# A change to a kernel

A Trainium2 kernel in raw Bass. Each change is traced through the code before it is run; then its result is given, and at the end why.

## The kernel

This version passes the check below. Parts that the changes do not touch are left out, as marked.

~~~python
from contextlib import ExitStack
import concourse.bass as bass
from concourse import mybir
F32 = mybir.dt.float32
BF16 = mybir.dt.bfloat16
ALU = mybir.AluOpType
ACT = mybir.ActivationFunctionType
AX = mybir.AxisListType
P = 128
LEVELS = 3
MAX_LEVELS = 2
BANK = 512
# ... lines 13 to 19 left out
HALF = 64
# ... lines 21 to 24 left out
class Batch:
    def __init__(self, c):
        self.c = c
    def __add__(self, n):
        return Batch(self.c + n)
    def times(self, f, extra=0):
        return f * self.c + extra
    def uses(self, f, extra=0, ring=2):
        return f * (self.c // ring) + extra
    @property
    def index(self):
        return self.c
    def slot(self, ring=2):
        return self.c % ring
# ... lines 39 to 41 left out
class Chain:
    def __init__(self, eng, sem):
        self.eng, self.sem, self.n = eng, sem, 0
# ... lines 45 to 52 left out
def flamingo_kernel(nc, x, ctx_in, mask, g_xattn, g_ffn, Wq, bq, Wk, bk, Wv, bv, W_gate, W_qkv, out):
    B, T, C = x.shape
    H = W_gate.shape[0]
    DX = T // H
    DF = C // H
    PT = C // P
    GROUPS = 4
    HP = H // 2
    NP = len(PAIRS)
    MAX_X = NP * (DX + 1)
    ROWS_X = MAX_X + MAX_LEVELS
    assert T == P and C == PT * P and ROWS_X <= HALF and NP * DF == MAX_ROW
    assert P // GROUPS >= 2 * DX + 2 and H == GROUPS * GROUPS
    XATTN_SCALE = float(DX) ** -0.5
    FFN_SCALE = float(DF) ** -0.5
    pairs = nc.dram_tensor("pairs", (B, 2, NP, DX, 2, HP, C), BF16).ap()
    aug_pairs = nc.dram_tensor("aug_pairs", (B, 2, NP, C), BF16).ap()
    qf_levels = nc.dram_tensor("qf_levels", (B, LEVELS, DF, H, T), BF16).ap()
    with ExitStack() as stack:
        def sb(name, shape, dt=F32):
            return stack.enter_context(nc.sbuf_tensor(name, shape, dt))
        def sem(name):
# ... lines 75 to 87 stand in the diff
        ident_bf = sb("ident_bf", [P, P], BF16)
        causal_bf = sb("causal_bf", [P, P], BF16)
        ones_row = sb("ones_row", [1, P])
        half_power = sb("half_power", [P, 1])
        first_head = sb("first_head", [P, H])
        w_rows = sb("w_rows", [P, 3, P])
        wqkv_rows = sb("wqkv_rows", [P, 3 * C // P, C])
        wgate_rows = sb("wgate_rows", [H, C])
        wT = sb("wT", [P, 3, P])
        bias_rows = sb("bias_rows", [1, 2, P])
        bias_perm = sb("bias_perm", [1, 2, P])
        bias_col = sb("bias_col", [P, 2])
        bv_all = sb("bv_all", [P, P])
        gates_in = sb("gates_in", [P, 2])
        gates = sb("gates", [P, 2])
        mask_rows = sb("mask_rows", [B * PT, P])
        mask_col = sb("mask_col", [P, B * PT])
        mask_gate = sb("mask_gate", [P, B * PT])
        mask_b = sb("mask_b", [B, C])
        aug_f = sb("aug_f", [B, 2, C])
        aug_r = sb("aug_r", [B, 2, C])
        aug_levels = sb("aug_levels", [B, 2, LEVELS, C], BF16)
        wfT = sb("wfT", [P, PT, 3 * C + H])
        xs = sb("xs", [P, B, C])
# ... lines 112 to 116 left out
        xn = sb("xn", [P, C])
# ... lines 118 to 121 left out
        v_sum = sb("v_sum", [P, PT, P])
# ... lines 123 to 126 left out
        neg_max = sb("neg_max", [P, 2, 2, HP * PT])
# ... lines 128 to 161 left out
        S = {}
        for name in (
            "weights_in bias_in gates_in bv_in maskrow_in mask_in qkv_in "
            "const_ready pool_chain dve_chain fill_ready ones_in causal_ready w_transposed w_copied "
            "wf_transposed wf_copied "
            "bias_ordered bias_mm bias_copied tanh_done aug_ready maskT_mm maskcol_ready aug_written vcols_zero vcols_ready "
            "norm_stats rstd_ready xn_ready qk_mm v_mm qk_copied v_added qk_masked qk_high qk_resid qk_mid qk_low v_ready "
            "scores_max max_taken max_split maxT_mm maxT_copied scores_exp exp_done pv_done pv_copied "
            "outT_mm attn_normed attnT_mm x_updated "
# ... lines 171 to 187 left out
        def schedule(cross_step, causal_step):
            for s in range(-4, B + 2):
                cross_step(Batch(s))
            for s in range(1, B + 1):
# ... lines 192 to 194 left out
        JOIN = B + 1
# ... lines 196 to 201 left out
        K_AHEAD = 6
        K_COL, G_COL, V_COL = C, 2 * C, 2 * C + H
        FFN_WEIGHTS = 4
        FROM_SP = 2
        def ffn_weights_due(s):
            return s.c - FFN_WEIGHTS if 0 <= s.c - FFN_WEIGHTS < 4 else None
        def live(b):
            return 0 <= b.c < B
# ... lines 210 to 216 left out
        def load_max(eng, b):
            if not live(b):
                return
            eng.wait_ge(S["maxT_copied"], b.times(1, 1))
            for par in range(2):
                first = par * HALF + MAX_X
                eng.dma_start(stacks[first:first + MAX_LEVELS, b.slot(RING), 0],
# ... lines 224 to 227 left out
        def _(sp):
# ... lines 229 to 247 left out
            for pair, level, n in K_RUNS:
                sp.dma_start(aug_pairs[:, 1, pair:pair + n], aug_levels[:, 1, level:level + 1].to_broadcast([B, n, C]))\
                    .then_inc(S["aug_written"], DMA)
            def load_inputs(b):
# ... lines 252 to 258 left out
                if b.c + 2 < B:
# ... lines 260 to 269 left out
            def load_stack(b):
# ... lines 271 to 276 left out
                for par in range(2):
                    first = par * HALF
                    sp.dma_start(stacks[first:first + NP * DX, b.slot(RING)].rearrange("p s h c -> p s (h c)"),
                                 pairs[b.index][:, :, :, par].rearrange("s n d h c -> (n d) s (h c)"))\
                        .then_inc(stack_in[b.slot(RING)], DMA)
                    first += NP * DX
                    for side in range(2):
                        sp.dma_start(stacks[first:first + NP, b.slot(RING), side],
# ... lines 285 to 343 left out
            for i in range(2):
                sp.wait_ge(levels_out[i], B // 2 * LEVEL_DMAS * DMA)
                sp.wait_ge(f_levels_out[i], B // 2 * PT * DMA)
            sp.wait_ge(S["aug_written"], 2 * LEVELS * DMA)
            sp.wait_ge(out_written, B * DMA)
        @block.gpsimd
        def _(pool):
# ... lines 351 to 357 left out
            def inverse_std(r, mv, ready, signal, b):
                pool.wait_ge(ready, b.times(1, 1))
                chain(nc.gpsimd.tensor_scalar(r, mv[:, 1:2], EPS, None, ALU.add))
                nc.gpsimd.tensor_tensor(r, r, half_power[:, :], ALU.pow).then_inc(signal, 1)
            def place_values(b):
                pool.wait_ge(S["v_added"], b.times(1, 1))
# ... lines 364 to 373 left out
                for t in range(PT):
                    for slot in range(2):
                        dst = v_cols[:, b.slot(V_RING), t, :, :].rearrange("p (r s j) x -> p r s j x", s=2, j=GROUPS)
                        src = v_sum[:, t, :].rearrange("p (r s j d) -> p r s j d", s=2, j=GROUPS, d=DX)
# ... lines 378 to 391 left out
            def cross_step(s):
# ... lines 393 to 396 left out
                for new in entering(s):
                    levels = qk_levels[:, new.slot()]
                    pool.wait_ge(S["qk_copied"], new.times(2, 2))
# ... lines 400 to 422 left out
            def causal_step(s):
# ... lines 424 to 443 left out
                if live(before):
                    pool.wait_ge(S["f_y_ready"], before.times(1, 1))
                    nc.gpsimd.tensor_tensor(xs[:, before.index, :], y_f[:, :], xs[:, before.index, :], ALU.add)\
# ... lines 447 to 449 left out
        def _(pe):
# ... lines 451 to 453 left out
            for n in range(3):
                last = nc.tensor.transpose(psum[:, BANK_A, n * P:(n + 1) * P], w_rows[:, n, :], ident[:, :])
            last.then_inc(S["w_transposed"], 1)
            pe.wait_ge(S["bias_ordered"], 2)
            for n in range(2):
                last = mm(psum[:, BANK_B, n:n + 1], bias_perm[0:1, n, :], ones_row[0:1, 0:1], start=True, stop=True)
            last.then_inc(S["bias_mm"], 1)
            pe.wait_ge(S["w_copied"], 3)
            def turn_mask():
                pe.wait_ge(S["maskrow_in"], DMA)
                nc.tensor.transpose(psum[:, bank_max[0], 0:B * PT], mask_rows[:, :], ident[0:B * PT, 0:B * PT])\
                    .then_inc(S["maskT_mm"], 1)
            def project_k(b, turned):
                if live(turned):
                    pe.wait_ge(S["maxT_copied"], turned.times(1, 1))
                pe.wait_ge(in_loaded[b.slot(RING)], b.uses(2 * DMA, 2 * DMA, RING))
                reached(pe, S["v_added"], b, 1)
                mm(psum[:, BANK_C, C:2 * C], wT[:, 1, :], ctx[:, b.slot(RING), :], start=True, stop=True)\
                    .then_inc(S["qk_mm"], 1)
            def project_q(b, turned):
                pe.wait_ge(S["xn_ready"], b.times(1, 1))
                if turned:
                    pe.wait_ge(S["maxT_copied"], turned.times(1, 1))
# ... lines 477 to 484 stand in the diff
                last.then_inc(S["v_mm"], 1)
            def max_free(b, h):
                if h == 0:
                    pe.wait_ge(stack_in[b.slot(RING)], b.uses(STACK_DMAS * DMA, STACK_DMAS * DMA, RING))
                reached(pe, S["max_taken"], b, H, h + 1 - len(bank_max))
            def max_scores(b, h, t):
                first = h % 2 * HALF
                last = mm(psum[:, bank_max[b.times(H, h) % len(bank_max)], t * C:(t + 1) * C],
                          stacks[first:first + MAX_X, b.slot(RING), 0, h // 2, t * P:(t + 1) * P],
# ... lines 494 to 504 stand in the diff
                                    max_levels[:, :, :, :].rearrange("p r l x -> p (r l x)"),
                                    ident_bf[:, :]).then_inc(S["maxT_mm"], 1)
            def exp_free(b, h):
                if h == 0:
                    if b.c == 0:
                        pe.wait_ge(S["ones_in"], 2 * DMA)
                    pe.wait_ge(max_in[b.slot()], b.uses(2 * DMA, 2 * DMA))
                reached(pe, S["exp_done"], b, H, h - 1)
            def exp_scores(b, h, t):
                first = h % 2 * HALF
                last = mm(psum[:, bank_exp[h % 2], t * C:(t + 1) * C],
                          stacks[first:first + ROWS_X, b.slot(RING), 1, h // 2, t * P:(t + 1) * P],
                          stacks[first:first + ROWS_X, b.slot(RING), 0, h // 2, :], start=True, stop=True)
                if t == PT - 1:
                    last.then_inc(S["scores_exp"], 1)
            def value_product(b, quad, t):
                region = quad // 2
                if t == 0:
                    pe.wait_ge(S["exp_done"], b.times(H, GROUPS * (quad + 1)))
                    if quad == 0:
                        pe.wait_ge(S["v_ready"], b.times(1, 1))
                        reached(pe, S["pv_copied"], b, 1)
                for j in range(GROUPS):
                    last = mm(psum[j * 32:(j + 1) * 32, BANK_PV, region * C:(region + 1) * C],
                              v_cols[:, b.slot(V_RING), t, GROUPS * quad + j, :],
                              probs[:, quad % 2, j, t * C:(t + 1) * C],
                              start=(quad % 2 == 0 and t == 0), stop=(quad % 2 == 1 and t == PT - 1),
                              skip_group_check=True)
                if t == PT - 1:
                    last.then_inc(S["pv_done"], 1)
# ... lines 535 to 540 stand in the diff
                        last = nc.tensor.transpose(psum[:, bank_outputs(b), n * P:(n + 1) * P],
                                                   pv_out[:, r * C + t * P:r * C + (t + 1) * P], ident[:, :])
# ... lines 543 to 548 stand in the diff
                    last = nc.tensor.transpose(psum[:, bank_back(b), t * P:(t + 1) * P], attn_t[:, t, :], ident[:, :])
                last.then_inc(S["attnT_mm"], 1)
            def turn_ffn_weights(s, part):
# ... lines 552 to 569 stand in the diff
                    b, e = lagged(s, h, LAG, H)
                    quad, j = divmod(e, GROUPS)
                    if live(nxt):
                        max_free(nxt, h)
                    if live(b):
                        exp_free(b, e)
                    for t in range(PT):
                        if live(nxt):
                            max_scores(nxt, h, t)
                        if live(b):
                            exp_scores(b, e, t)
                    if j % 2:
                        b, q = (b + -1, GROUPS - 1) if quad == 0 else (b, quad - 1)
                        if live(b):
# ... lines 584 to 615 stand in the diff
                        f_project_kg(Batch(0))
                    if at == (-2, 4):
                        f_turn_x(Batch(1))
                    if at == (-2, 7):
                        f_project_q(Batch(1))
                    if at == (-2, 11):
                        f_turn_k(Batch(0))
                    if at == (-2, 13):
                        f_project_kg(Batch(1))
                        f_project_v(Batch(1))
                    if at in ((-1, 1), (-1, 3), (-1, 5), (-1, 7)):
                        f_max_scores(Batch(0), h // 2)
                    if at == (-1, 6):
                        f_turn_x(Batch(2))
                    if at == (-1, 9):
                        f_project_q(Batch(2))
                    if at == (-1, 10):
                        f_turn_max(Batch(0))
                    if at == (-1, 11):
                        f_project_kg(Batch(2))
# ... lines 636 to 643 left out
            def bank_turn_x(b):
                return BANK_C if b.c == 0 else BANK_B
            def f_turn_x(b):
                pe.wait_ge(S["f_xn"], b.times(1, 1))
                if b.c == 0:
                    pe.wait_ge(S["maxT_copied"], B - 1)
# ... lines 650 to 652 left out
            def f_project_kg(b):
                reached(pe, S["f_k_selected"], b, 1)
                pe.wait_ge(S["f_xnT"], b.times(1, 1))
                for c in range(PT):
                    last = mm(psum[:, BANK_A, 0:C + H], xnT[:, c, :], wfT[:, c, K_COL:K_COL + C + H],
                              start=(c == 0), stop=(c == PT - 1))
                last.then_inc(S["f_kg_mm"], 1)
            def f_project_v(b):
                pe.wait_ge(S["f_q_copied"], b.times(1, 1))
                for c in range(PT):
                    last = mm(psum[:, BANK_C, C:2 * C], xnT[:, c, :], wfT[:, c, V_COL:V_COL + C],
                              start=(c == 0), stop=(c == PT - 1))
                last.then_inc(S["f_v_mm"], 1)
            def f_project_q(b):
                pe.wait_ge(S["f_xnT"], b.times(1, 1))
                reached(pe, S["f_v_selected"], b, 1)
                if b.c < 2:
                    pe.wait_ge(S["maxT_copied"], B - 1 + b.c)
                for t in range(PT):
                    for c in range(PT):
                        last = mm(psum[:, BANK_C, t * T:(t + 1) * T], wfT[:, c, t * P:(t + 1) * P], xnT[:, c, :],
# ... lines 674 to 681 left out
            def f_max_scores(b, n):
# ... lines 683 to 685 left out
                if n == (0 if b.c < 1 else 1):
                    reached(pe, S["f_maxT_copied"], b, 1)
                    if b.c == 1:
                        pe.wait_ge(S["x_updated"], B - 1)
# ... lines 690 to 711 left out
            def f_value_product(b):
                pe.wait_ge(S["f_masked"], b.times(4, 4))
                if b.c == 0:
                    pe.wait_ge(S["attn_normed"], B)
# ... lines 716 to 719 left out
            def f_turn_outputs(b):
                pe.wait_ge(S["f_pv_copied"], b.times(1, 1))
                for j in range(GROUPS):
                    last = nc.tensor.transpose(psum[:, BANK_B, j * P:(j + 1) * P], pvf_out[:, j * T:(j + 1) * T],
                                               ident[:, :])
                last.then_inc(S["f_outT_mm"], 1)
            def f_units(s):
                before, nxt, new = s + -1, s + 1, s + 3
                for n in range(4):
                    if live(s):
                        f_exp_scores(s, n)
                    if live(nxt):
                        f_max_scores(nxt, n)
                    if n == 0 and s.c == 0:
                        turn_outputs(Batch(B - 1))
                    if n == 2 and live(new):
                        f_turn_x(new)
            def f_after_units(s):
                before, nxt, nxt2, new = s + -1, s + 1, s + 2, s + 3
# ... lines 739 to 744 left out
                if live(nxt):
                    f_turn_max(nxt)
# ... lines 747 to 752 left out
                if live(new):
                    f_project_v(new)
            def causal_step(s):
                f_units(s)
                f_after_units(s)
            schedule(cross_step, causal_step)
        @block.scalar
        def _(act):
            def copy(dst, src, bias=0.0, scale=1.0, function=ACT.Copy):
                return nc.scalar.activation(dst, src, function, bias=bias, scale=scale)
            for n, w in enumerate((Wq, Wk, Wv)):
                act.dma_start(w_rows[:, n, :], w).then_inc(S["weights_in"], DMA)
            for n, v in enumerate((bq, bk)):
                act.dma_start(bias_rows[:, n, :], v.rearrange("(a n) -> a n", a=1)).then_inc(S["bias_in"], DMA)
            act.wait_ge(S["bias_in"], 2 * DMA)
            for n, scale in enumerate((XATTN_SCALE, 1.0)):
                copy(bias_perm[:, n, :].rearrange("a (d r h) -> a d r h", r=2, h=HP),
                     bias_rows[:, n, :].rearrange("a (h r d) -> a d r h", r=2, d=DX), scale=scale).then_inc(S["bias_ordered"], 1)
            act.wait_ge(S["bias_mm"], 1)
            for n in range(2):
# ... lines 773 to 778 stand in the diff
                        last = b + -1
                        act.wait_ge(max_in[last.slot()], last.uses(2 * DMA, 2 * DMA))
                    copy(max_rows[:, :], psum[0:MAX_LEVELS * H * PT, BANK_C, 0:P // 2].bitcast(BF16))\
                        .then_inc(S["maxT_copied"], 1)
                def copy_ffn_weights(part):
                    act.wait_ge(S["wf_transposed"], part + 1)
# ... lines 785 to 800 stand in the diff
                        act.wait_ge(S["bias_copied"], 2)
                    act.wait_ge(S["qk_mm"], b.times(2, 2 if b.c < K_AHEAD else 2 - n))
                    if n == 1:
                        reached(act, S["qk_masked"], b, 1)
                    copy(qk_raw[:, n, :], psum[:, BANK_C, n * C:(n + 1) * C], bias=bias_col[:, n:n + 1],
                         function=ACT.Identity).then_inc(S["qk_copied"], 1)
                for h in range(H):
                    b, e = lagged(s, h, LAG, H)
                    quad, j = divmod(e, GROUPS)
                    if h == 15 and live(before):
                        act.wait_ge(S["pv_done"], before.times(4, 4))
                        copy(pv_out[:, :], psum[:, BANK_PV, :]).then_inc(S["pv_copied"], 1)
                    if live(b):
                        act.wait_ge(S["scores_exp"], b.times(H, e + 1))
                        if j == 0:
# ... lines 816 to 833 stand in the diff
                                    last = new + -2
# ... lines 835 to 846 stand in the diff
                        write_k_levels(act, Batch(0))
                    if h == 7 and s.c == -4:
                        act.wait_ge(S["maskT_mm"], 1)
                        copy(mask_col[:, :], psum[:, bank_max[0], 0:B * PT]).then_inc(S["maskcol_ready"], 1)
                    if h == 15 and s.c == -3:
# ... lines 852 to 863 stand in the diff
                    if at == (-2, 5):
                        f_copy_x(Batch(1))
                    if at == (-2, 6):
                        f_weigh_heads(Batch(0))
                    if at == (-2, 8):
                        f_copy_q(Batch(1))
                        f_high_q(Batch(1))
                    if at == (-2, 12):
                        f_copy_k(Batch(0))
                        f_mid_q(Batch(1))
                    if at == (-2, 14):
                        f_copy_logit(Batch(1))
                    if at == (-1, 2):
                        f_weigh_heads(Batch(1))
                    if at == (-1, 7):
                        f_copy_x(Batch(2))
                    if at == (-1, 10):
                        f_copy_q(Batch(2))
                        f_copy_max(Batch(0))
                        f_high_q(Batch(2))
# ... lines 884 to 890 left out
            def f_weigh_heads(b):
                act.wait_ge(S["f_logit"], b.times(1, 1))
                nc.scalar.activation(gate_e[:, :], neg_logit[:, :], ACT.Exp, bias=top_neg[:, 0:1], scale=-1.0,
                                     accum_out=gate_sum[:, 0:1]).then_inc(S["f_gate_e"], 1)
            def f_copy_x(b):
                act.wait_ge(S["f_xnT_mm"], b.times(1, 1))
                copy(xnT[:, :, :], psum[:, BANK_C if b.c == 0 else BANK_B, 0:PT * T].rearrange("p (c t) -> p c t", c=PT))\
                    .then_inc(S["f_xnT"], 1)
            def f_copy_q(b):
                act.wait_ge(S["f_q_mm"], b.times(1, 1))
                reached(act, S["f_q_low"], b, 1)
                copy(qf_f[:, :], psum[:, BANK_C, 0:PT * T]).then_inc(S["f_q_copied"], 1)
            def f_copy_logit(b):
                act.wait_ge(S["f_kg_mm"], b.times(1, 1))
                copy(neg_logit[:, :], psum[:, BANK_A, C:C + H], scale=-1.0).then_inc(S["f_logit_in"], 1)
            def f_high_q(b):
# ... lines 907 to 910 left out
                copy(qf_lev[:, 0, :], qf_f[:, :]).then_inc(S["f_q_high"], 1)
            def f_mid_q(b):
                act.wait_ge(S["f_q_resid"], b.times(1, 1))
                copy(qf_lev[:, 1, :], qf_rest[:, :]).then_inc(S["f_q_mid"], 1)
            def f_copy_max(b):
# ... lines 916 to 919 left out
                copy(maxf_rows[:, :], psum[0:MAX_LEVELS * H, bank_max_f(b, 1), 0:P // 2].bitcast(BF16))\
                    .then_inc(S["f_maxT_copied"], 1)
            def f_copy_values(b):
                act.wait_ge(S["f_pv_done"], b.times(1, 1))
                copy(pvf_out[:, :], psum[:, BANK_PV, :]).then_inc(S["f_pv_copied"], 1)
            def f_copy_k(b):
                act.wait_ge(S["f_kT_mm"], b.times(1, 1))
                copy(kf_stack[:, b.slot(RING), :], psum[0:ROWS, bank_max_f(b, 0), 0:T // 2].bitcast(BF16))\
                    .then_inc(S["f_kT"], 1)
            def causal_step(s):
                before, nxt, nxt2, new = s + -1, s + 1, s + 2, s + 3
# ... lines 931 to 941 left out
                if live(nxt):
                    f_copy_max(nxt)
# ... lines 944 to 954 left out
        def _(dve):
# ... lines 956 to 958 left out
            def copy_weights():
                dve.wait_ge(S["w_transposed"], 1)
                v.tensor_scalar(wT[:, 0, :].rearrange("p (d r h) -> p h r d", r=2, h=HP),
                                psum[:, BANK_A, 0:P].rearrange("p (h r d) -> p h r d", r=2, h=HP),
                                XATTN_SCALE, None, ALU.mult).then_inc(S["w_copied"], 1)
                v.tensor_copy(wT[:, 1, :].rearrange("p (d r h) -> p h r d", r=2, h=HP),
                              psum[:, BANK_A, P:2 * P].rearrange("p (h r d) -> p h r d", r=2, h=HP)).then_inc(S["w_copied"], 1)
                v.tensor_copy(wT[:, 2, :], psum[:, BANK_A, 2 * P:3 * P]).then_inc(S["w_copied"], 1)
# ... lines 967 to 985 left out
            def normalise(b, dst, mv, r, signal):
                v.tensor_scalar(dst[:, :], xs[:, b.index, :], mv[:, 0:1], r, ALU.subtract, ALU.mult)\
                    .then_inc(signal, 1)
            def normalise_outputs(part, b, mark=None):
                rows = psum[:, bank_outputs(b), :].rearrange("p (g j x) -> p g j x", g=2 * PT, j=GROUPS)
                if part == 0:
                    dve.wait_ge(S["outT_mm"], b.times(1, 1))
                    return chain.mark(v.reciprocal(recip[:, :].rearrange("p (g j s) -> p g j s", g=2 * PT, j=GROUPS),
                                                   rows[:, :, :, 2 * DX:2 * DX + 2]))
                chain.passed(mark)
                if part == 1:
                    return chain.mark(v.tensor_tensor(
                        recip_g[:, :].rearrange("p (t n) -> p t n", t=PT), recip[:, :].rearrange("p (t n) -> p t n", t=PT),
                        mask_gate[:, bass.ds(b.times(PT), PT)].unsqueeze(2).to_broadcast([P, PT, 2 * 8]), ALU.mult))
                dst = attn_t[:, :, :].rearrange("p t (r s j d) -> p (t r) s j d", r=2, s=2, j=GROUPS)
                scale = recip_g[:, :].rearrange("p (g j s) -> p g j s", g=2 * PT, j=GROUPS)
                for slot in range(2):
                    last = v.tensor_tensor(dst[:, :, slot, :, :], rows[:, :, :, slot * DX:(slot + 1) * DX],
                                           scale[:, :, :, slot].unsqueeze(3).to_broadcast([P, 2 * PT, GROUPS, DX]),
                                           ALU.mult)
# ... lines 1006 to 1011 stand in the diff
                                     S["max_split"], mark)
                def moments_part(part, b, mark=None):
                    i = b.slot(RING)
                    if part == 0:
                        dve.wait_ge(x_loaded[b.slot(2 * RING)], b.uses(DMA, DMA, 2 * RING))
                    return moments(part, b, stats[:, i, :], meanvar[:, i, :], S["norm_stats"], mark)
                if live(s):
                    dve.wait_ge(S["max_taken"], s.times(H, H))
                    split = split_part(0, None)
                if s.c == -4:
                    moments_part(1, Batch(0), moments_part(0, Batch(0)))
                    copy_weights()
# ... lines 1024 to 1035 stand in the diff
                    if at == (-3, 2):
                        ramp[-3].normalise_new()
                    if at == (-3, 7):
                        ramp[-3].moments_next()
                    if at == (-2, 1):
                        ramp[-2].normalise_new()
                    if at == (-2, 4):
                        ramp[-2].rank_heads()
                        ramp[-2].first_maxima()
                    if at == (-2, 6):
                        ramp[-2].maxima()
                    if at == (-2, 7):
                        ramp[-2].values()
                    if at == (-1, 0):
                        ramp[-1].enter()
                    if at == (-1, 2):
                        ramp[-1].first_maxima()
                    if at == (-1, 6):
                        ramp[-1].maxima()
                    if at == (-1, 10):
                        ramp[-1].values()
                    if at == (0, 0):
                        ramp[0].enter()
                    if at == (0, 2):
                        ramp[0].first_maxima()
                    if at == (0, 6):
                        ramp[0].maxima()
                    if at == (0, 10):
                        ramp[0].values()
                    if h in (12, 13) and s.c > -4:
# ... lines 1066 to 1076 stand in the diff
                            reached(dve, S["v_ready"], new, 1)
                            v.tensor_tensor(v_sum[:, :, :],
                                            psum[:, BANK_C, 0:PT * P].rearrange("p (t o) -> p t o", t=PT),
                                            bv_all[:, :].unsqueeze(1).to_broadcast([P, PT, P]), ALU.add)\
                                .then_inc(S["v_added"], 1)
                    if h == 3 and s.c == -4:
                        split_mask()
                        for b in moments_due(s):
                            moments_part(1, b, moments_part(0, b))
                    if h == 15 and s.c == -3:
                        v.memset(v_cols[:, 1], 0.0).then_inc(S["vcols_zero"], 1)
                    if h == 5 and s.c == -2:
                        for n in range(2, V_RING):
                            v.memset(v_cols[:, n], 0.0).then_inc(S["vcols_zero"], 1)
                    if h == 15 and s.c == -2:
                        v.memset(one_rows[:, :], 1.0).then_inc(S["fill_ready"], 1)
                    if h == 4 and s.c == -1:
# ... lines 1094 to 1105 stand in the diff
            def lay_out_k(part, mark):
                k_rows = kf_rows[:, 0:MAX_ROW].rearrange("p (g d) -> p g d", d=DF)
                kk = kv_one[:, 0, :].unsqueeze(1)
                chain.passed(mark)
                if part == 0:
                    return chain.mark(v.tensor_copy(k_rows[:, 0:3, :], kk.to_broadcast([P, 3, DF])))
                if part == 1:
                    return chain.mark(v.tensor_tensor(kf_rest[:, :, :], kk.to_broadcast([P, 2, DF]), k_rows[:, 0:2, :],
                                                      ALU.subtract))
                if part == 2:
                    return chain.mark(v.tensor_copy(k_rows[:, 3:5, :], kf_rest[:, :, :]))
                v.tensor_tensor(k_rows[:, 5, :], kf_rest[:, 0, :], k_rows[:, 3, :], ALU.subtract).then_inc(S["f_kT_in"], 1)
            def finish(part, b, mark=None):
                rows = psum[:, BANK_B, :].rearrange("p (j g x) -> p j g x", j=GROUPS, g=GROUPS)
                if part == 0:
                    dve.wait_ge(S["f_outT_mm"], b.times(1, 1))
                    return chain.mark(v.reciprocal(recip_f[:, :].rearrange("p (j g) -> p j g", j=GROUPS), rows[:, :, :, DF]))
                reached(dve, S["f_out_ready"], b, 1)
                chain.passed(mark)
                v.tensor_tensor(y_f[:, :].rearrange("p (g j d) -> p j g d", g=GROUPS, j=GROUPS), rows[:, :, :, 0:DF],
                                recip_f[:, :].rearrange("p (j g) -> p j g", j=GROUPS).unsqueeze(3)
                                .to_broadcast([P, GROUPS, GROUPS, DF]), ALU.mult).then_inc(S["f_y_ready"], 1)
            class Causal:
                def __init__(self, s):
                    self.before, self.nxt, self.nxt2, self.new, self.new2 = s + -1, s + 1, s + 2, s + 3, s + 4
                    self.head = self.recip = self.gate = self.value = None
                def reduce_max(self, n):
                    nxt = self.nxt
                    if live(nxt):
                        dve.wait_ge(S["f_scores_max"], nxt.times(4, n + 1))
                        v.tensor_reduce(out=neg_max_f[:, n * GROUPS:(n + 1) * GROUPS],
                                        in_=psum[:, bank_max_f(nxt, n), :]
                                        .rearrange("p (h t) -> p h t", h=GROUPS), op=ALU.max, axis=AX.X, negate=True)\
                            .then_inc(S["f_max_taken"], 1)
                def split_part(self, part, mark=None):
                    if live(self.nxt):
# ... lines 1142 to 1157 left out
                def top_logit(self):
                    nxt2 = self.nxt2
                    if live(nxt2):
                        dve.wait_ge(S["f_logit_in"], nxt2.times(1, 1))
                        v.tensor_reduce(out=top_neg[:, 0:1], in_=neg_logit[:, :], op=ALU.min, axis=AX.X)\
                            .then_inc(S["f_logit"], 1)
                def rank_top(self):
                    nxt2 = self.nxt2
                    if live(nxt2):
# ... lines 1167 to 1170 left out
                        self.head = chain.mark(v.tensor_reduce(out=rank_top[:, :], in_=rank[:, :], op=ALU.max, axis=AX.X))
# ... lines 1172 to 1179 left out
                def choose_value(self):
                    nxt2 = self.nxt2
                    if live(nxt2):
                        dve.wait_ge(S["f_v_mm"], nxt2.times(1, 1))
                        if nxt2.c == 0:
                            dve.wait_ge(S["maxT_copied"], B)
                        self.choose(1, psum[:, BANK_C, C:2 * C], S["f_v_selected"])
                def choose_key(self):
                    nxt2 = self.nxt2
                    if live(nxt2):
                        dve.wait_ge(S["f_kg_mm"], nxt2.times(1, 1))
                        self.choose(0, psum[:, BANK_A, 0:C], S["f_k_selected"])
                    if live(self.before):
                        self.recip = finish(0, self.before)
                    if live(nxt2):
                        dve.wait_ge(S["f_k_selected"], nxt2.times(1, 1))
                        kv = chain.mark(v.tensor_reduce(out=kv_one[:, 0, :], in_=kv_sel[:, 0], op=ALU.add, axis=AX.X))
# ... lines 1197 to 1199 left out
                def sum_values(self):
                    nxt2 = self.nxt2
                    if live(nxt2):
                        dve.wait_ge(S["f_v_selected"], nxt2.times(1, 1))
                        self.value = chain.mark(v.tensor_reduce(out=kv_one[:, 1, :], in_=kv_sel[:, 1], op=ALU.add, axis=AX.X))
# ... lines 1205 to 1217 left out
                def maxima(self):
                    nxt, nxt2 = self.nxt, self.nxt2
# ... lines 1220 to 1223 left out
                    if live(nxt):
                        dve.wait_ge(S["f_max_taken"], nxt.times(4, 4))
# ... lines 1226 to 1230 left out
                def values(self):
# ... lines 1232 to 1236 left out
            def causal_step(s):
# ... lines 1238 to 1240 left out
                step.maxima()
                step.values()
# ... lines 1243 to 1262 left out
~~~

## The check

Each version is built for the chip and then run in the instruction-level simulator with its race detector on. The run must end, and the outputs must be finite and agree with the reference within bounds. A version can fail by a data race, a semaphore race, a deadlock, NaN or inf, wrong values, a read of memory that it has not written, or a refusal by the build. The simulator fills memory that was never written with NaN and refuses most reads of bytes that still belong to an earlier tile.

## Change 1, to the kernel above

~~~diff
--- before.py
+++ after.py
@@ -75,13 +75,33 @@
             return stack.enter_context(nc.semaphore(name))
         psum = stack.enter_context(nc.psum_tensor("psum", [P, 8, BANK], F32))
         BANK_PV, BANK_A, BANK_B, BANK_C = 4, 5, 6, 7
-        bank_max = [0, BANK_A, BANK_B]
+        bank_max = [0, 1, BANK_A, BANK_B]
         BANK_D = 1
+        JOINED = B - 3
+        class Slots:
+            def __init__(self, s):
+                late = s.c - 2 >= JOINED
+                alone = s.c < 0
+                self.outputs = 1 if late else 2
+                self.scale = (3, 5) if late else (2, 2)
+                self.back = 7 if late else 10
+                self.add = 9 if late else 10
+                self.maxima = 3 if late or s.c < 2 else 5
+                self.xn = 3 if alone else 6
+                self.q = 5 if alone else 8
+                self.values = 9 if alone else 12
+                self.v_sum = 11 if alone else 14
+                self.high = 9 if alone else 10
+                self.mid = 12 if alone else 13
         def bank_max_f(b, n):
             return BANK_D if b.c >= 1 and n % 2 else 0
         def bank_outputs(b):
+            if b.c < JOINED:
+                return BANK_C
             return BANK_PV if b.c == B - 1 else BANK_D
         def bank_back(b):
+            if b.c < JOINED:
+                return BANK_C
             return BANK_B if b.c == B - 1 else BANK_D
         bank_exp = [2, 3]
         ident = sb("ident", [P, P])
@@ -477,8 +497,10 @@
                 if b.c >= K_AHEAD:
                     pe.wait_ge(S["qk_copied"], b.times(2, 1))
                 mm(psum[:, BANK_C, 0:C], wT[:, 0, :], xn[:, :], start=True, stop=True).then_inc(S["qk_mm"], 1)
-            def project_v(b):
+            def project_v(b, out_b):
                 pe.wait_ge(S["qk_copied"], b.times(2, 2))
+                if live(out_b):
+                    pe.wait_ge(S["x_updated"], out_b.times(1, 1))
                 for t in range(PT):
                     last = mm(psum[:, BANK_C, t * P:(t + 1) * P], ctx[:, b.slot(RING), t * P:(t + 1) * P], wT[:, 2, :],
                               start=True, stop=True)
@@ -494,11 +516,17 @@
                           stacks[first:first + MAX_X, b.slot(RING), 1, h // 2, :], start=True, stop=True)
                 if t == PT - 1:
                     last.then_inc(S["scores_max"], 1)
+            def bank_c_free(s):
+                pe.wait_ge(S["v_added"], min(s.c + 4, B))
+                if K_AHEAD <= s.c + 4 < B:
+                    pe.wait_ge(S["qk_copied"], 2 * (s.c + 4) + 1)
+                if ffn_weights_due(s + -1) is not None:
+                    pe.wait_ge(S["wf_copied"], min(PT * (ffn_weights_due(s + -1) + 1), 3 * PT + 1))
             def turn_max(b):
                 pe.wait_ge(S["max_split"], b.times(1, 1))
-                pe.wait_ge(S["v_added"], min(b.c + 4, B))
-                if K_AHEAD <= b.c + 4 < B:
-                    pe.wait_ge(S["qk_copied"], 2 * (b.c + 4) + 1)
+                bank_c_free(b)
+                if live(b + -2) and bank_outputs(b + -2) == BANK_C:
+                    pe.wait_ge(S["attn_normed"], b.times(1, -1))
                 if b.c == B - 1:
                     pe.wait_ge(S["f_q_copied"], 1)
                 nc.tensor.transpose(psum[0:MAX_LEVELS * H * PT, BANK_C, 0:P // 2].bitcast(BF16),
@@ -535,6 +563,10 @@
             def turn_outputs(b):
                 reached(pe, S["x_updated"], b, 1)
                 pe.wait_ge(S["pv_copied"], b.times(1, 1))
+                if bank_outputs(b) == BANK_C:
+                    bank_c_free(b + 2)
+                if bank_outputs(b) == BANK_D:
+                    pe.wait_ge(S["max_taken"], H * B)
                 for t in range(PT):
                     for r in range(2):
                         n = t * 2 + r
@@ -543,6 +575,9 @@
                 last.then_inc(S["outT_mm"], 1)
             def turn_back(b):
                 pe.wait_ge(S["attn_normed"], b.times(1, 1))
+                if bank_back(b) == BANK_C:
+                    pe.wait_ge(S["maxT_copied"], b.times(1, 3))
+                    pe.wait_ge(S["qk_copied"], 2 * min(b.c + 3 + 3, B))
                 if b.c == B - 1:
                     pe.wait_ge(S["f_xnT"], 4)
                 for t in range(PT):
@@ -552,18 +587,20 @@
                 if part == 0:
                     pe.wait_ge(S["qkv_in"], 2 * DMA)
                 pe.wait_ge(S["x_updated"], s.c - 1)
+                pe.wait_ge(S["v_added"], s.c + 5)
                 if part < 3:
                     for c in range(PT):
                         for t in range(PT):
-                            last = nc.tensor.transpose(psum[:, BANK_D, c * C + t * P:c * C + (t + 1) * P],
+                            last = nc.tensor.transpose(psum[:, BANK_C, c * C + t * P:c * C + (t + 1) * P],
                                                        wqkv_rows[:, part * PT + t, c * P:(c + 1) * P], ident[:, :])
                 else:
                     for c in range(PT):
-                        last = nc.tensor.transpose(psum[:, BANK_D, c * H:(c + 1) * H],
+                        last = nc.tensor.transpose(psum[:, BANK_C, c * H:(c + 1) * H],
                                                    wgate_rows[:, c * P:(c + 1) * P], ident[0:H, 0:H])
                 last.then_inc(S["wf_transposed"], 1)
             def cross_step(s):
                 out_b, nxt = s + -2, s + 1
+                slots = Slots(s)
                 if s.c == -1:
                     pe.wait_ge(S["maskcol_ready"], 1)
                 for h in range(H):
@@ -584,32 +621,33 @@
                             value_product(b, q, j // 2)
                     if place(s, h) == (-2, 3):
                         f_project_v(Batch(0))
-                    if h == 3 and live(s):
+                    if h == 0 and K_AHEAD <= s.c + 4 < B:
+                        if ffn_weights_due(s + -1) is not None:
+                            pe.wait_ge(S["wf_copied"], min(PT * (ffn_weights_due(s + -1) + 1), 3 * PT + 1))
+                        project_k(s + 4, Batch(-1))
+                    if h == slots.maxima and live(s):
                         turn_max(s)
-                    if h == 11 and ffn_weights_due(s) is not None:
+                    if h == 14 and ffn_weights_due(s) is not None:
                         turn_ffn_weights(s, ffn_weights_due(s))
                     for new in entering(s):
-                        if h == 5:
+                        if h == slots.q:
                             if new.c < K_AHEAD:
                                 project_k(new, s)
                             project_q(new, s if live(s) else None)
-                        if h == 9:
-                            project_v(new)
-                    if h == H - 1 and K_AHEAD <= s.c + 5 < B:
-                        project_k(s + 5, Batch(-1))
+                        if h == slots.values:
+                            project_v(new, out_b)
                     if h == 7 and s.c == -4:
                         turn_mask()
-                    if h == 1 and live(out_b) and out_b.c < B - 1:
-                        if ffn_weights_due(s + -1) is not None:
-                            pe.wait_ge(S["wf_copied"], min(PT * (ffn_weights_due(s + -1) + 1), 3 * PT + 1))
+                    if h == slots.outputs and live(out_b) and out_b.c < B - 1:
                         turn_outputs(out_b)
-                    if h == 7 and live(out_b):
+                    if h == slots.back and live(out_b):
                         turn_back(out_b)
                     at = place(s, h)
-                    if at == (-3, 6):
+                    if at == (-3, 12):
                         pe.wait_ge(S["causal_ready"], 1)
+                        pe.wait_ge(S["x_updated"], JOINED)
                         f_turn_x(Batch(0))
-                    if at == (-3, 9):
+                    if at == (-3, 14):
                         f_project_q(Batch(0))
                     if at == (-2, 2):
                         pe.wait_ge(S["max_taken"], H * B)
@@ -773,6 +811,7 @@
                 copy(bias_col[:, n:n + 1], psum[:, BANK_B, n:n + 1]).then_inc(S["bias_copied"], 1)
             def cross_step(s):
                 before = s + -1
+                slots = Slots(s)
                 def copy_max(b):
                     act.wait_ge(S["maxT_mm"], b.times(1, 1))
                     if b.c >= 1:
@@ -785,16 +824,16 @@
                     if part == 0:
                         for c in range(PT):
                             copy(wfT[:, c, 0:C].rearrange("p (d h) -> p h d", h=H),
-                                 psum[:, BANK_D, c * C:(c + 1) * C].rearrange("p (h d) -> p h d", h=H),
+                                 psum[:, BANK_C, c * C:(c + 1) * C].rearrange("p (h d) -> p h d", h=H),
                                  scale=FFN_SCALE).then_inc(S["wf_copied"], 1)
                     elif part < 3:
                         first = K_COL if part == 1 else V_COL
                         for c in range(PT):
                             copy(wfT[:, c, first:first + C].rearrange("p (d h) -> p h d", h=H),
-                                 psum[:, BANK_D, c * C:(c + 1) * C].rearrange("p (h d) -> p h d", h=H))\
+                                 psum[:, BANK_C, c * C:(c + 1) * C].rearrange("p (h d) -> p h d", h=H))\
                                 .then_inc(S["wf_copied"], 1)
                     else:
-                        copy(wfT[:, :, G_COL:G_COL + H], psum[:, BANK_D, 0:PT * H].rearrange("p (c h) -> p c h", c=PT))\
+                        copy(wfT[:, :, G_COL:G_COL + H], psum[:, BANK_C, 0:PT * H].rearrange("p (c h) -> p c h", c=PT))\
                             .then_inc(S["wf_copied"], 1)
                 def copy_projection(b, n):
                     if b.c == 0 and n == 1:
@@ -816,18 +855,18 @@
                             reached(act, S["pv_done"], b, 4, quad - 1)
                         nc.scalar.activation(probs[:, quad % 2, j, :], psum[:, bank_exp[e % 2], :], ACT.Exp)\
                             .then_inc(S["exp_done"], 1)
-                    if h == 3 and live(s):
+                    if h == slots.maxima and live(s):
                         copy_max(s)
                         if s.c < FROM_SP:
                             load_max(act, s)
-                    if h == 13 and ffn_weights_due(s) is not None:
+                    if h == 15 and ffn_weights_due(s) is not None:
                         copy_ffn_weights(ffn_weights_due(s))
                     for new in entering(s):
-                        if h == 5:
+                        if h == slots.q:
                             if new.c < K_AHEAD:
                                 copy_projection(new, 1)
                             copy_projection(new, 0)
-                        n = h - 9
+                        n = h - slots.high
                         if n in (0, 1):
                             if n == 0:
                                 if new.c >= 2:
@@ -835,12 +874,12 @@
                                     act.wait_ge(levels_out[last.slot()], last.uses(LEVEL_DMAS * DMA, LEVEL_DMAS * DMA))
                                 act.wait_ge(S["qk_masked"], new.times(1, 1))
                             copy(qk_levels[:, new.slot(), n, 0, :], qk_f[:, n, :]).then_inc(S["qk_high"], 1)
-                        n = h - 12
+                        n = h - slots.mid
                         if n in (0, 1):
                             if n == 0:
                                 act.wait_ge(S["qk_resid"], new.times(1, 1))
                             copy(qk_levels[:, new.slot(), n, 1, :], qk_rest[:, n, :]).then_inc(S["qk_mid"], 1)
-                    if h == 0 and K_AHEAD <= s.c + 4 < B:
+                    if h == 1 and K_AHEAD <= s.c + 4 < B:
                         copy_projection(s + 4, 1)
                     if h == 7 and s.c == -3:
                         act.wait_ge(S["qk_low"], 1)
@@ -852,12 +891,12 @@
                         act.wait_ge(S["gates_in"], 2 * DMA)
                         nc.scalar.activation(gates[:, :], gates_in[:, :], ACT.Tanh).then_inc(S["tanh_done"], 1)
                     at = place(s, h)
-                    if at == (-3, 7):
+                    if at == (-3, 13):
                         f_copy_x(Batch(0))
-                    if at == (-3, 10):
+                    if at == (-3, 15):
                         f_copy_q(Batch(0))
                         f_high_q(Batch(0))
-                    if at == (-3, 13):
+                    if at == (-2, 1):
                         f_mid_q(Batch(0))
                     if at == (-2, 2):
                         f_copy_logit(Batch(0))
@@ -1006,6 +1045,7 @@
                 last.then_inc(S["attn_normed"], 1)
             def cross_step(s):
                 out_b, nxt = s + -2, s + 1
+                slots = Slots(s)
                 split = stat = norm = None
                 def split_part(part, mark):
                     return split_max(part, neg_max[:, s.slot()], [max_levels[:, :, l, :] for l in range(MAX_LEVELS)],
@@ -1024,12 +1064,12 @@
                 if live(s):
                     split_part(1, split)
                 for h in range(H):
-                    if live(nxt):
+                    if h % 2 and live(nxt):
+                        first = bank_max[nxt.times(H, h - 1) % len(bank_max)]
                         dve.wait_ge(S["scores_max"], nxt.times(H, h + 1))
-                        v.tensor_reduce(out=neg_max[:, nxt.slot(), h % 2, h // 2 * PT:(h // 2 + 1) * PT],
-                                        in_=psum[:, bank_max[nxt.times(H, h) % len(bank_max)], :]
-                                        .rearrange("p (t c) -> p t c", t=PT), op=ALU.max, axis=AX.X, negate=True)\
-                            .then_inc(S["max_taken"], 1)
+                        v.tensor_reduce(out=neg_max[:, nxt.slot(), :, h // 2 * PT:(h // 2 + 1) * PT],
+                                        in_=psum[:, first:first + 2, :].rearrange("p n (t c) -> p n t c", t=PT),
+                                        op=ALU.max, axis=AX.X, negate=True).then_inc(S["max_taken"], 2)
                     at = place(s, h)
                     if at == (-4, 12):
                         ramp[-4].moments_next()
@@ -1066,11 +1106,11 @@
                         for b in moments_due(s):
                             stat = moments_part(h - 12, b, stat)
                     for new in entering(s):
-                        if h == 3:
+                        if h == slots.xn:
                             dve.wait_ge(S["rstd_ready"], new.times(1, 1))
                             reached(dve, S["qk_mm"], new, 2)
                             normalise(new, xn, meanvar[:, new.slot(RING), :], rstd[:, new.slot(RING), :], S["xn_ready"])
-                        if h == 11:
+                        if h == slots.v_sum:
                             if new.c == 0:
                                 dve.wait_ge(S["bv_in"], DMA)
                             dve.wait_ge(S["v_mm"], new.times(1, 1))
@@ -1094,12 +1134,12 @@
                         dve.wait_ge(S["maskcol_ready"], 1)
                         dve.wait_ge(S["tanh_done"], 1)
                         v.tensor_scalar(mask_gate[:, :], mask_col[:, :], gates[:, 0:1], None, ALU.mult)
-                    if h == 3 and live(out_b):
+                    if h == slots.scale[0] and live(out_b):
                         norm = normalise_outputs(0, out_b)
                         norm = normalise_outputs(1, out_b, norm)
-                    if h == 5 and live(out_b):
+                    if h == slots.scale[1] and live(out_b):
                         normalise_outputs(2, out_b, norm)
-                    if h == 9 and live(out_b):
+                    if h == slots.add and live(out_b):
                         dve.wait_ge(S["attnT_mm"], out_b.times(1, 1))
                         v.tensor_tensor(xs[:, out_b.index, :], psum[:, bank_back(out_b), 0:C], xs[:, out_b.index, :], ALU.add)\
                             .then_inc(S["x_updated"], 1)
~~~

### Trace

1. The diff, in order.
- Set-up: `bank_max` becomes `[0, 1, BANK_A, BANK_B]`, that is banks 0, 1, 5, 6. `JOINED = B - 3` and class `Slots` (the h of each task) are new. `bank_outputs` and `bank_back` give BANK_C (7) for b < B-3.
- `project_v(b, out_b)` adds a wait on `x_updated`.
- `bank_c_free` is new. `turn_max` uses it and adds a wait on `attn_normed`.
- `turn_outputs` adds waits by bank. `turn_back` adds waits on `maxT_copied` and `qk_copied`.
- `turn_ffn_weights` moves from BANK_D to BANK_C, with a wait on `v_added`.
- PE `cross_step`: `project_k` goes from h = 15 of the step before to h = 0; the other tasks follow `Slots`; `f_turn_x(Batch(0))` moves to (-3, 12) and waits on `x_updated`.
- Scalar: slots move, and the weights copy reads BANK_C.
- Vector: one reduce over two banks at odd h with `then_inc(S["max_taken"], 2)`; the normalise, v_sum and add slots move.

2. Sizes. A bank is 512 fp32 and holds PT*C, with C = PT*128, so PT = 2 and C = 256. H = 16. Does the pair read stay in two adjacent banks? `first = bank_max[nxt.times(H, h - 1) % len(bank_max)]`, where 16*nxt is 0 mod 4 and h-1 is even, so the index is 0 or 2: banks 0,1 or 5,6. The output `neg_max[:, slot, :, h//2*2 : +2]` is [P, 2, 2], which matches a reduce over c of [P, 2, 2, 256]. One PSUM input and an SBUF output suit VectorE.

3. Ring counts. `max_free` waits for `max_taken` of 16b + h + 1 - 4, taking the left-out `reached` as a wait on that product. With g = 16b + h, an odd g needs g-3, and the pair (g-5, g-4) brings the count to exactly g-3. An even g needs g-3, and the pair (g-4, g-3) brings g-2. Each bank is free before reuse, and PE at h needs only pairs ending by h-3, so the pairing cannot lock.

4. Is an increment of 2 from a VectorE instruction legal? The Trainium skill's overview says compute semaphores step by 1. No printed line shows a builder refusing 2, so this stays a small risk of H.

5. Bank 1 at the tail. `turn_outputs(B-3)` at s = B-1 writes bank 1 and waits for `max_taken` of H*B, which VectorE reaches in step B-2. That closes the overlap with the last max scores.

6. Which batch enters at step s? The K copy at step s is `copy_projection(s + 4, 1)` and needs `qk_mm` of 2(s+4)+1, so every projection of batch s+3 was issued earlier. `project_q` of s+4 needs `qk_copied` of 2(s+4)+1. Were batch s+3 to enter at step s, its Q would come after a K copy that waits for it. So batch s+4 enters at step s, which agrees with `min(s.c + 4, B)` for `v_added` at the start of step s. `entering` itself is left out.

7. Bank 7 over a middle step, s = 2 (out_b 0, new 6), on PE:
- h = 0: `project_k(6)` writes columns 256:512. It waits for `v_added` of 6, and step 1 ended with `project_v(5)`.
- h = 2: `turn_outputs(0)` writes the whole bank; `bank_c_free(2)` waits for `v_added` 6 and `qk_copied` 13, so K of 6 has been copied.
- h = 5: `turn_max(2)` writes columns 0:64 and waits for `attn_normed` of 1, so batch 0's outputs have been read.
- h = 8: `project_q(6)` writes columns 0:256 after `maxT_copied` of 3.
- h = 10: `turn_back(0)` writes columns 0:256.
- h = 12: `project_v(6)` writes columns 0:256 after `qk_copied` 14 and `x_updated` 1.

8. What holds `turn_back(0)` until ScalarE has read Q of batch 6? Its line is `pe.wait_ge(S["qk_copied"], 2 * min(b.c + 3 + 3, B))`, which is 2*6 = 12. Batches 0 to 5 bring 12, K of 6 brings 13, and the Q copy brings 14. The wait was already met before h = 2, where 13 was required. So it does not cover `copy_projection(new, 0)`, which reads `psum[:, BANK_C, 0:C]`.

9. Does another wait close it?
- `attn_normed` of 1 comes from VectorE at h = 2, and `maxT_copied` of 3 from ScalarE at h = 5. Both precede the Q copy.
- `exp_free` at PE h = 10 waits for `exp_done` up to e-1, so it covers the exp of ScalarE's h = 8. In that iteration the exp is issued before the `h == slots.q` copy, so its completion says nothing of the copy. The h = 9 exp would show the copy's issue, but it is not waited for.
- `value_product` waits on exps of an earlier quad.
- `max_free` at h = 10 needs VectorE's pair (6, 7). VectorE has waited for no Q copy by then: `slots.xn` at 6 waits on `rstd_ready` and `qk_mm` only.

Nothing orders the ScalarE read before the PE write in the same bank and columns. The PSUM page of the Trainium skill says TensorE writing while ScalarE reads one bank × quadrant is a collision, and the reader may get wrong data.

10. How often? At s = 3 the wait is 14 and Q of batch 7 brings 16. The shortfall of 2 recurs until s + 4 reaches B, where no batch enters and the last Q was ordered earlier by `project_v`. So it spans s = 2 to B-5.

11. Other places. `turn_ffn_weights` waits for `v_added` of s+5, up to 12 at s = 7. That needs B of at least 12; B is not printed. Its VectorE producer is at h = 14 and needs scores only up to h = 13, so with such a B it does not lock. Bank 7 after the weights is guarded by `wf_copied` before the call of `project_k` and in `bank_c_free`: 2, 4, 6, then 7, matching two copies per part and one for the gate.

12. `project_v(new, out_b)` waits for `x_updated` of out_b+1, from VectorE's add at h = 10. That add needs `attnT_mm` from PE h = 10, so there is no cycle, and the attnT read is ordered before V is written. With no entering batch, `turn_back`'s `maxT_copied` of b+3 covers the next step's `turn_outputs`.

13. Weighing. The missing order in `turn_back` is present on every schedule in steps 2 to B-5, and a race detector needs no unlucky timing to see it. It comes before any effect on values. The increment of 2 and the size of B are lesser doubts. The forecast is a data race on BANK_C between the Q copy and the transpose back.

Verdict before the run: it fails with a data race (chance of passing: 8 in 100).

### Result

The version failed with a data race.

~~~text
PsumBankConflict: PSUM bank conflict (core 0): PE WRITE(psum) and the earlier Activation READ(psum) both use PSUM bank 7, partitions 0-31, and nothing orders them: the earlier instruction is Activation instruction #90 and engine PE is only synchronized with Activation instructions through #89.
Prior Instruction I-5104 : ACT Activation wait:S[qk_mm]>=14 out=[dt.float32@qk_raw_set:[[512, 128], [1, 256]]] in=[dt.float32@psum_set+3584:[[4096, 128], [1, 256]], dt.float32@bias_col_set:[[2, 128], [1, 1]], 1, 0] func=ActivationFunctionType.Identity  update:S[qk_copied]++1
Current Instruction I-1650 :  PE Matmult wait:S[qk_copied]>=12 out=[dt.float32@psum_set+3584:[[4096, 128], [1, 128]]] in=[dt.float32@ident_set:[[128, 128], [1, 128]], dt.float32@attn_t_set:[[256, 128], [1, 128]]] start_tensor_calc=True stop_tensor_calc=True is_transpose=True tile_size=(128, 128) tile_position=(0, 0) 
~~~

## Trying a fix

Step 8 found this fault. The Activation read updates `qk_copied` to 14, being batch 6's Q copy on bank 7 after `qk_mm` 14; the PE transpose is `turn_back(0)`, waiting for only 12. The repair must wait for 2*(b.c + 7), capped at 2*B.

~~~diff
--- before.py
+++ after.py
@@ -578,5 +578,5 @@
                 if bank_back(b) == BANK_C:
                     pe.wait_ge(S["maxT_copied"], b.times(1, 3))
-                    pe.wait_ge(S["qk_copied"], 2 * min(b.c + 3 + 3, B))
+                    pe.wait_ge(S["qk_copied"], 2 * min(b.c + 3 + 4, B))
                 if b.c == B - 1:
                     pe.wait_ge(S["f_xnT"], 4)
~~~

At s = 2 the wait becomes 14, the count batch 6's Q copy brings, so its read ends before the transpose. PE issues that projection at h = 8, before waiting at h = 10, and ScalarE's copy needs nothing later from PE. The cap keeps the tail reachable. The main remaining risk is a hidden fault, chiefly `turn_ffn_weights` waiting for `v_added` of s+5, which reaches 12 at s = 7 and locks if B is below 12. Chance of passing: 82 in 100.

The patched version passed the check.

The run confirms that a wait of 14 removes the reported conflict and leaves none that the check finds; the patched version was not run on a chip. The patch cures the fault: the Q copy must complete before the transpose overwrites its columns. PE, whose queue is in order, now waits for that copy in h = 10; `project_v` already waited for the same count in h = 12. The feared lock did not occur, so `v_added` does reach 12 and B is at least 12. The printed code shows no other place to mend.

## Why change 1 failed

The PSUM page of the Trainium skill gives the rule: TensorE writing while ScalarE reads one bank × quadrant raises `PSUM_COLLISION` and can give the reader wrong data. Before the change `bank_back` gave BANK_D or BANK_B, so the transpose and the Q copy used separate banks. On the chip the Q copy could read wrong data if the two overlap, or read the transposed output in place of Q if the transpose lands first (not run).

The trace in hindsight. The forecast was right. Step 8 decided it, with step 9: the wait was already met, and no other wait reaches the Q copy. Step 1 is loose in one clause: `turn_ffn_weights` moves from h = 11 to a fixed h = 14, so not every other PE task follows `Slots`.

The result settles step 6, inferred because `entering` is left out: batch 6 enters in step 2. The patched version keeps the increment of 2 from step 4, so the builder accepts it there. It also keeps step 11's wait on `v_added` and completes, so that wait can be met.

Step 3 rested on the left-out `reached`, step 9 also on `lagged`. Step 10's later steps were not reported by the failing run, which names batch 6's copy alone.

To carry over. When a task moves into a PSUM bank that other tasks share, check that some wait, direct or through another engine, orders the new write after the last reader of the data before it. If a semaphore threshold is to do this, compare it with the count which that reader brings, here 14 and not 12. A wait that an earlier line on the same engine already exceeds orders nothing new, as long as the semaphore is not reset or lowered in between.
